# A change to a kernel

A Trainium2 kernel in raw Bass. Each change is traced through the code before it is run; then its result is given, and at the end why.

## The inputs

From the reference program:

~~~python
kernel_name = 'mk_xattn_ffn_d1_seqx_r4_8d5bec'
~~~

The reference program's inputs, by name, type and shape:

~~~text
x: float32 [64, 128, 256]
ctx_768: float32 [64, 128, 192]
L0_xattn_Wq: float32 [256, 1024]
L0_xattn_Wk: float32 [192, 1024]
L0_xattn_Wv: float32 [192, 1024]
L0_xattn_Wo: float32 [1024, 256]
L0_xattn_bo: float32 [256]
L0_xattn_q_down: float32 [256, 32]
L0_xattn_q_up: float32 [32, 1024]
L0_xattn_q_alpha: float32 [1]
L0_xattn_k_down: float32 [192, 32]
L0_xattn_k_up: float32 [32, 1024]
L0_xattn_k_alpha: float32 [1]
L0_xattn_v_down: float32 [192, 32]
L0_xattn_v_up: float32 [32, 1024]
L0_xattn_v_alpha: float32 [1]
L0_xattn_o_down: float32 [1024, 32]
L0_xattn_o_up: float32 [32, 256]
L0_xattn_o_alpha: float32 [1]
L0_xattn_Wk_ipa: float32 [192, 1024]
L0_xattn_Wv_ipa: float32 [192, 1024]
L0_ffn_w1: float32 [1024, 256]
L0_ffn_conv_w: float32 [1024, 1, 3]
L0_ffn_conv_b: float32 [1024]
L0_ffn_w2: float32 [256, 1024]
~~~

## The kernel

This version passes the check below. Parts that the changes do not touch are left out, as marked.

~~~python
from contextlib import ExitStack
import concourse.bass as bass
from concourse import mybir
F32 = mybir.dt.float32
F32R = mybir.dt.float32r
BF16 = mybir.dt.bfloat16
ALU = mybir.AluOpType
ACT = mybir.ActivationFunctionType
AX = mybir.AxisListType
P = 128
SEQS, TOK, DM = 64, 128, 256
CD = 192
HEADS, DH = 16, 64
ID = HEADS * DH
RANK = 32
IPA = 4
ORG = TOK - IPA
HID = 1024
NB = 4
GROUPS = SEQS // NB
T = NB * TOK
PAIRS = HEADS // 2
QUADS = HEADS // 4
CHUNKS = QUADS * NB
HALVES = 2 * CHUNKS
CT = HID // P
LN_EPS = 1e-5
CLIP = 1e-5
MAGIC = 12582912.0
UNITS = 2 + 6 * QUADS
U_Q, U_K, U_V = (0, 3), (1, 4), (2, 5)
N_STATS, N_VAR, N_POW, N_NORM = 0, 2, 3, 5
N_XT = 8
N_CSPLIT = 10
N_Q, N_K, N_V = (10, 14), (11, 15), (13, 16)
N_QUAD = (0, 8, 16, 23)
PROJECT_HALVES = N_V[1] + N_QUAD[-1] + 2
M_X2 = (4, 6)
M_STATS = 7
M_POW, M_NORM = 8, 9
M_QT, M_BC1 = 12, 13
M_F1 = 14
M_HMAX = M_F1 + 11
M_HT, M_BC2 = M_HMAX + 4, M_HMAX + 5
M_Q2 = M_HMAX + 6
M_F2 = (M_Q2 + 3, M_Q2 + 5)
FINISH_HALVES = M_F2[1] + 2
class At:
    def __init__(self, off, reg=None, lo=None, hi=None):
        self.off, self.reg = off, reg
        self.lo, self.hi = (off, off) if reg is None else (lo, hi)
    def shift(self, k):
        return At(self.off + k, self.reg, self.lo + k, self.hi + k)
    def exists(self, first=0):
        return self.lo >= first and self.hi < GROUPS
    def count(self, per, k):
        return per * self.off + k if self.reg is None else self.reg * per + (per * self.off + k)
def chunk_at(g, s):
    return (g.shift(-1), s + CHUNKS) if s < 0 else (g, s)
def quad_at(n):
    return N_QUAD.index(n) if n in N_QUAD else None
def need(eng, sem, value):
    if isinstance(value, int) and value <= 0:
        return
    eng.wait_ge(sem, value)
def run_groups(eng, steps):
    for g in (0, 1):
        for n in range(HALVES):
            steps(At(g), n)
    with eng.Fori(2, GROUPS - 1) as reg:
        for n in range(HALVES):
            steps(At(0, reg, 2, GROUPS - 2), n)
    for g in (GROUPS - 1, GROUPS, GROUPS + 1):
        for n in range(HALVES):
            steps(At(g), n)
def program(nc, x, ctxT, cipaT, Wq, Wk, Wv, Wo, bo, q_downT, q_up, k_downT, k_up, v_downT, v_up, o_downT, o_up,
            alphas, Wk_ipa, Wv_ipa, w1T, conv_w, conv_b, w2T, out):
    with ExitStack() as ctx:
        def sb(name, shape, dt=F32):
            return ctx.enter_context(nc.sbuf_tensor(name, shape, dt))
        def sem(name):
            return ctx.enter_context(nc.semaphore(name))
        WQ = [sb(f"WQ{i}", [P, 2, ID], F32R) for i in "hl"]
        WK = [sb(f"WK{i}", [P, ID], F32R) for i in "hl"]
        WKR = [sb(f"WKR{i}", [P, ID], F32R) for i in "hl"]
        WV = [sb(f"WV{i}", [P, ID], F32R) for i in "hl"]
        WVR = [sb(f"WVR{i}", [P, ID], F32R) for i in "hl"]
        WO = sb("WO", [P, PAIRS, DM])
        W1 = sb("W1", [P, 2, HID], BF16)
        W2 = sb("W2", [P, CT, DM], BF16)
        KIPA = sb("KIPA", [P, PAIRS, SEQS * IPA])
        BO = sb("BO", [P, DM])
        CW = sb("CW", [P, CT, 3])
        CB = sb("CB", [P, CT])
        WD = sb("WD", [P, 2])
        IDF = sb("IDF", [P, P])
        IDB = sb("IDB", [P, P], BF16)
        ONES = sb("ONES", [P, P])
        HALF = sb("HALF", [P, NB])
        XIN = sb("XIN", [P, NB, DM])
        CRAW = sb("CRAW", [P, T])
        RRAW = sb("RRAW", [P, T])
        XT = [sb(f"XT{i}", [P, 2, T], F32R) for i in "hl"]
        CTH = [sb(f"CT{i}", [P, T], F32R) for i in "hl"]
        CTR = sb("CTR", [P, T], F32R)
        QM = sb("QM", [P, PAIRS, 2, T])
        KT = sb("KT", [P, PAIRS, NB, TOK])
        V = sb("V", [P, NB, ID])
        SM = [sb(f"SM{i}", [P, 4, TOK]) for i in range(2)]
        PT = sb("PT", [P, 4, TOK])
        OT = [sb(f"OT{i}", [P, 2, TOK]) for i in range(2)]
        MX = [sb(f"MX{i}", [P, 8]) for i in range(2)]
        SU = [sb(f"SU{i}", [P, 8]) for i in range(2)]
        RC = [sb(f"RC{i}", [P, 8]) for i in range(2)]
        XRES = sb("XRES", [P, NB, DM])
        X2 = sb("X2", [P, NB, DM])
        Q1T = sb("Q1T", [P, 2, T], BF16)
        BC = sb("BC", [P, T])
        GB = [sb(f"GB{i}", [P, NB, TOK]) for i in range(4)]
        H = sb("H", [P, CT, T])
        BS = [sb(f"BS{i}", [P, NB, 6]) for i in range(2)]
        MV = [sb(f"MV{i}", [P, NB, 2]) for i in range(2)]
        VE = [sb(f"VE{i}", [P, NB]) for i in range(2)]
        RS = [sb(f"RS{i}", [P, NB]) for i in range(2)]
        AM = [sb(f"AM{i}", [P, NB]) for i in range(2)]
        AR = [sb(f"AR{i}", [P, NB]) for i in range(2)]
        AS = [sb(f"AS{i}", [P, NB]) for i in range(2)]
        AD = [sb(f"AD{i}", [P, NB]) for i in range(2)]
        SMALL = sb("SMALL", [P, 8])
        IDLE = [sb(f"IDLE{i}", [P, QUADS + 1]) for i in range(2)]
# ... lines 131 to 133 left out
        OUTT = H[:, 0:NB, T // 2:T]
        DIAG, HM = GB[0], GB[1]
        PS = ctx.enter_context(nc.psum_tensor("PS", [P, 8, 512], F32))
        psS = PS[:, 0, :].rearrange("p (h k) -> p h k", h=4)
        psT = PS[:, 1, :].rearrange("p (h k) -> p h k", h=4)
        psO = PS[:, 2, 0:2 * TOK].rearrange("p (a k) -> p a k", a=2)
        psY = [PS[:, 3 + i, :].rearrange("p (b d) -> p b d", b=2) for i in range(2)]
        psU = [PS[:, 5 + i, :] for i in range(2)]
# ... lines 142 to 158 left out
        vipa_in = [sem(f"vipa_in{q}") for q in range(QUADS)]
        s_full, max_done, sub_done, exp_done, sum_done, rec_done, p_done = (
            sem(n) for n in ("s_full", "max_done", "sub_done", "exp_done", "sum_done", "rec_done", "p_done"))
        t_full, pt_done, o_full, ot_done, y_done = (sem(n) for n in ("t_full", "pt_done", "o_full", "ot_done", "y_done"))
        xres_in, xres_done, x2_done = sem("xres_in"), sem("xres_done"), sem("x2_done")
# ... lines 164 to 170 left out
        hm_done, ht_full = sem("hm_done"), sem("ht_full")
# ... lines 172 to 174 left out
        vipa_dram = nc.dram_tensor("v_ipa_rows", [SEQS * IPA, ID], F32, kind="Internal").ap()
# ... lines 176 to 198 left out
        DU_O = len(du)
        DU_N = DU_O + 4
# ... lines 201 to 206 left out
        def _(sp):
            def rows(t, r, src):
                return sp.dma_start(t[0:r, :], src)
            sp.wait_ge(factors_zero, 1)
            for t, src in ((q_dn_t, q_downT), (k_dn_t[:, 0:CD], k_downT), (v_dn_t[:, 0:CD], v_downT),
                           (k_dn_t[:, CD:256], k_downT[:, P:CD]), (v_dn_t[:, CD:256], v_downT[:, P:CD]),
                           (q_up_t, q_up), (k_up_t, k_up), (v_up_t, v_up), (o_dn_t, o_downT), (o_up_t, o_up)):
                rows(t, RANK, src).then_inc(small_in, 16)
            sp.dma_start(SMALL[:, 0:4], alphas.broadcast_to([P, 4])).then_inc(small_in, 16)
            sp.dma_start(BO[:], bo.broadcast_to([P, DM])).then_inc(small_in, 16)
            sp.dma_start(CW[:], conv_w).then_inc(small_in, 16)
            sp.dma_start(CB[:], conv_b).then_inc(small_in, 16)
# ... lines 219 to 232 left out
            def seqs(t, g):
                v = t.rearrange("(g b) t d -> g t b d", b=NB)
                return v[g.off if g.reg is None else g.reg + g.off]
# ... lines 236 to 251 left out
            def attend(g, n):
                if n == 12 and g.exists():
                    need(sp, x2_done, g.count(2, 0))
                    sp.dma_start(XRES[:], seqs(x, g)).then_inc(xres_in, 16)
            def finish(g, n):
                if n == FINISH_HALVES - 1:
                    sp.wait_ge(fin_done, g.count(2, 2))
                    sp.dma_start(seqs(out, g), OUTT).then_inc(out_done, 16)
            for n in range(PROJECT_HALVES):
                project(At(0), n)
            def steps(g, n):
                attend(g, n)
                if g.exists(1):
                    project(g, n + HALVES)
                if g.shift(1).exists(1):
                    project(g.shift(1), n)
                if g.shift(-2).exists():
                    finish(g.shift(-2), n + HALVES)
                if g.shift(-1).exists():
                    finish(g.shift(-1), n)
# ... lines 272 to 274 left out
        def _(pe):
            mm = pe.matmul
            pe.wait_ge(small_in, 14 * 16)
            for i in range(DU_N):
                need(pe, du_used, i - 4)
                bank = PS[:, i % 5, :]
                if i < DU_O:
                    dn, k, up, c, _, _ = du[i]
                    mm(bank, dn[:, P * k:P * k + P], up[:, 512 * c:512 * c + 512], start=True, stop=True).then_inc(du_full, 1)
                else:
                    for a in range(2):
                        k = 2 * (i - DU_O) + a
                        m = mm(bank[:, DM * a:DM * a + DM], o_dn_t[:, P * k:P * k + P], o_up_t, start=True, stop=True)
                    m.then_inc(du_full, 1)
            pe.wait_ge(wsum, 2)
            mm(PS[:, 5, 0:2], ONES[:], SMALL[:, 4:6], start=True, stop=True).then_inc(wsum_all, 1)
            pe.wait_ge(w_in[4], 6 * 16)
            for i in range(12):
                need(pe, kv_used, i - 1)
                bank = PS[:, 6 + i % 2, :]
                if i < PAIRS:
                    mm(bank[:, 0:256], wki_raw[:, P * i:P * i + P], ci_t, start=True, stop=False)
                    mm(bank[:, 0:256], wkir_raw[0:64, P * i:P * i + P], cir_t[0:64, :], start=False, stop=True).then_inc(kv_full, 1)
                else:
                    a, c = divmod(i - PAIRS, 2)
                    mm(bank, ci_t[:, P * a:P * a + P], wvi_raw[:, 512 * c:512 * c + 512], start=True, stop=False)
                    mm(bank, cir_t[0:64, P * a:P * a + P], wvir_raw[0:64, 512 * c:512 * c + 512], start=False, stop=True).then_inc(kv_full, 1)
            def unit(g, u):
                need(pe, unit_free[u % 2], g.count(UNITS // 2, u // 2))
                return psU[u % 2]
            def project(g, n):
                if n in (N_XT, N_XT + 1):
# ... lines 307 to 309 left out
                    for b in range(NB):
                        m = pe.transpose(bank[:, TOK * b:TOK * b + TOK], XIN[:, b, P * k:P * k + P], IDF[:])
                    m.then_inc(unit_full, 1)
                for a in range(2):
                    q = quad_at(n - N_Q[a])
                    if q is not None:
# ... lines 316 to 319 left out
                        parts = [(w, xt, k) for k in range(2) for w, xt in ((0, 0), (0, 1), (1, 0))]
                        for i, (w, xt, k) in enumerate(parts):
                            m = mm(bank, WQ[w][:, k, P * tile:P * tile + P], XT[xt][:, k, :], start=(i == 0), stop=(i == 5))
                        m.then_inc(unit_full, 1)
                    q = quad_at(n - N_K[a])
                    if q is not None:
# ... lines 326 to 328 left out
                        parts = [(WK[0], CTH[0]), (WK[0], CTH[1]), (WK[1], CTH[0]), (WKR[0], CTR), (WKR[1], CTR)]
                        for i, (w, c) in enumerate(parts):
                            m = mm(bank, w[:, tile], c[:], start=(i == 0), stop=(i == 4))
                        m.then_inc(unit_full, 1)
                    q = quad_at(n - N_V[a])
                    if q is not None:
# ... lines 335 to 337 left out
                        for b in range(2):
                            tok = slice(TOK * (2 * a + b), TOK * (2 * a + b) + TOK)
                            for i, (c, w) in enumerate(parts):
                                m = mm(bank[:, 256 * b:256 * b + 256], c[:, tok], w[:, cols], start=(i == 0), stop=(i == 4))
                        m.then_inc(unit_full, 1)
            def attend(g, n):
                s, half = divmod(n, 2)
                if half == 0:
                    gc, c = chunk_at(g, s - 2)
                    if gc.exists():
                        pe.wait_ge(p_done, gc.count(CHUNKS, c + 1))
                        for h in range(4):
                            m = pe.transpose(psT[:, h, :], SM[c % 2][:, h, :], IDF[:])
                        m.then_inc(t_full, 1)
                    if g.exists():
                        q, b = divmod(s, NB)
                        if b == 0:
                            u = 2 + 6 * q
                            pe.wait_ge(unit_free[0], g.count(UNITS // 2, (u + U_K[1]) // 2 + 1))
                            pe.wait_ge(unit_free[1], g.count(UNITS // 2, (u + U_Q[1]) // 2 + 1))
                            pe.wait_ge(kipa_in, g.count(QUADS, q + 1))
                        need(pe, sub_done, g.count(CHUNKS, s))
                        for h in range(4):
                            m = mm(psS[:, h, :], QM[:, 2 * q + h // 2, h % 2, TOK * b:TOK * b + TOK],
                                   KT[:, 2 * q + h // 2, b, :], start=True, stop=True)
                        m.then_inc(s_full, 1)
                    gc, c = chunk_at(g, s - 3)
                    if gc.exists():
                        q, b = divmod(c, NB)
                        pe.wait_ge(ot_done, gc.count(CHUNKS, c + 1))
                        if q == 0 and b % 2 == 0:
                            need(pe, x2_done, gc.count(2, b // 2 - 1))
                        for a in range(2):
                            m = mm(psY[b // 2][:, b % 2, :], OT[c % 2][:, a, :], WO[:, 2 * q + a, :],
                                   start=(q == 0 and a == 0 and b % 2 == 0), stop=(q == QUADS - 1 and a == 1),
                                   skip_group_check=True)
                        m.then_inc(y_done, 1)
                else:
                    gc, c = chunk_at(g, s - 2)
                    if gc.exists():
                        q, b = divmod(c, NB)
                        pe.wait_ge(pt_done, gc.count(CHUNKS, c + 1))
                        need(pe, ot_done, gc.count(CHUNKS, c))
                        if b == 0:
                            u = 2 + 6 * q
                            pe.wait_ge(unit_free[0], gc.count(UNITS // 2, (u + U_V[0]) // 2 + 1))
                            pe.wait_ge(unit_free[1], gc.count(UNITS // 2, (u + U_V[1]) // 2 + 1))
                            pe.wait_ge(vipa_in[q], gc.count(16, 16))
                        for h in range(4):
                            r = DH * (h % 2)
                            m = mm(psO[r:r + DH, h // 2, :], V[:, b, DH * (4 * q + h):DH * (4 * q + h) + DH],
                                   PT[:, h, :], start=True, stop=True)
                        m.then_inc(o_full, 1)
            def finish(g, n):
                if n == M_QT:
                    pe.wait_ge(q1_done, g.count(1, 1))
                    need(pe, fin_done, g.count(2, 0))
                    bank = psF.bitcast(BF16).rearrange("p (k b t) -> p k b t", k=2, b=NB)
                    for k in range(2):
                        for b in range(NB):
                            m = pe.transpose(bank[:, k, b, :], Q1[:, b, P * k:P * k + P], IDB[:])
                    m.then_inc(q1t_full, 1)
                if n == M_BC1:
                    pe.wait_ge(diag_done, g.count(2, 1))
                    pe.wait_ge(q1t_done, g.count(1, 1))
                    mm(psF, ONES[:], DIAG[:].rearrange("p b t -> p (b t)"), start=True, stop=True).then_inc(bc_full, 1)
                j = n - M_F1
                if 0 <= j < CT:
                    if j == 0:
                        pe.wait_ge(bc_done, g.count(2, 1))
                    else:
                        pe.wait_ge(g_done, g.count(CT, j))
                    for k in range(2):
                        m = mm(psF, W1[:, k, P * j:P * j + P], Q1T[:, k, :], start=(k == 0), stop=(k == 1))
                    m.then_inc(f1_full, 1)
                if n == M_HT:
                    pe.wait_ge(hm_done, g.count(NB, NB))
                    for b in range(NB):
                        m = pe.transpose(psF[:, TOK * b:TOK * b + TOK], HM[:, b, :], IDF[:])
                    m.then_inc(ht_full, 1)
                if n == M_BC2:
                    pe.wait_ge(diag_done, g.count(2, 2))
                    mm(psF, ONES[:], DIAG[:].rearrange("p b t -> p (b t)"), start=True, stop=True).then_inc(bc_full, 1)
                for c in range(2):
                    if n == M_F2[c]:
                        if c == 0:
                            pe.wait_ge(q2_done, g.count(CT, CT))
                        else:
                            pe.wait_ge(fin_done, g.count(2, 1))
                        for b in range(2):
                            tok = slice(TOK * (2 * c + b), TOK * (2 * c + b) + TOK)
                            for j in range(CT):
                                m = mm(psF[:, DM * b:DM * b + DM], Q2[j][:, tok], W2[:, j, :], start=(j == 0), stop=(j == CT - 1))
                        m.then_inc(f2_full, 1)
# ... lines 432 to 440 left out
            def steps(g, n):
                attend(g, n)
                if g.exists(1):
                    project(g, n + HALVES)
                if g.shift(1).exists(1):
                    project(g.shift(1), n)
                if g.shift(-2).exists():
                    finish(g.shift(-2), n + HALVES)
                if g.shift(-1).exists():
                    finish(g.shift(-1), n)
            run_groups(pe, steps)
        @block.scalar
        def _(act):
            for i, (raw, high, _, factor) in enumerate(splits):
                act.wait_ge(du_used, du_of_split[i])
                act.activation(high, raw, ACT.Identity, scale=factor).then_inc(w_high, 1)
            for i in range(12):
                act.wait_ge(kv_full, i + 1)
                bank = PS[:, 6 + i % 2, :]
                if i < PAIRS:
                    act.activation(KIPA[:, i, :], bank[:, 0:256], ACT.Identity).then_inc(kv_used, 1)
                else:
                    a, c = divmod(i - PAIRS, 2)
                    act.activation(vi_t[:, a, 512 * c:512 * c + 512], bank, ACT.Identity).then_inc(kv_used, 1)
            def project(g, n):
# ... lines 466 to 469 left out
                for a in range(2):
# ... lines 471 to 477 left out
                    if q is not None:
                        u = 2 + 6 * q + U_K[a]
                        act.wait_ge(unit_full, g.count(UNITS, u + 1))
                        act.activation(KT[:, 2 * q + a, :, 0:ORG], psU[u % 2].rearrange("p (b t) -> p b t", b=NB)[:, :, 0:ORG],
                                       ACT.Identity).then_inc(unit_free[u % 2], 1)
            def attend(g, n, half_of):
                s = n // 2
                gc, c = chunk_at(g, s - 2)
                if half_of == "pt" and gc.exists():
                    act.wait_ge(t_full, gc.count(CHUNKS, c + 1))
                    act.activation(PT[:], psT, ACT.Identity).then_inc(pt_done, 1)
                if half_of == "ot" and gc.exists():
                    act.wait_ge(o_full, gc.count(CHUNKS, c + 1))
                    act.activation(OT[c % 2][:], psO, ACT.Identity).then_inc(ot_done, 1)
                if half_of == "exp" and g.exists():
                    act.wait_ge(sub_done, g.count(CHUNKS, s + 1))
                    act.activation(SM[s % 2][:], SM[s % 2][:], ACT.Exp).then_inc(exp_done, 1)
            def finish(g, n):
                if n == M_QT + 1:
                    act.wait_ge(q1t_full, g.count(1, 1))
                    act.activation(Q1T[:].rearrange("p k t -> p (k t)"), psF.bitcast(BF16), ACT.Identity).then_inc(q1t_done, 1)
                for c, m in enumerate((M_BC1 + 1, M_BC2 + 1)):
                    if n == m:
                        act.wait_ge(bc_full, g.count(2, c + 1))
                        if c == 0:
                            need(act, q2_scaled, g.count(CT, 0))
                        else:
                            act.wait_ge(g_done, g.count(CT, CT))
                        act.activation(BC[:], psF, ACT.Identity).then_inc(bc_done, 1)
                j = n - M_F1 - 1
                if 0 <= j < CT:
                    act.wait_ge(g_done, g.count(CT, j + 1))
                    if j < NB:
                        need(act, out_done, g.count(16, 0))
                    act.activation(H[:, j, :].rearrange("p (b t) -> p b t", b=NB), GB[j % 4][:], ACT.Identity,
                                   bias=CB[:, j:j + 1], scale=CW[:, j, 1:2]).then_inc(t1_done, 1)
                j = n - M_F1 - 3
                if 0 <= j < CT:
                    act.wait_ge(t3_done, g.count(CT, j + 1))
                    act.activation(GB[j % 4][:], H[:, j, :].rearrange("p (b t) -> p b t", b=NB), ACT.Tanh,
                                   scale=0.5).then_inc(th_done, 1)
            for n in range(PROJECT_HALVES):
                if n == N_Q[0]:
                    act.wait_ge(zeroed, 2)
                project(At(0), n)
            act.wait_ge(small_in, 14 * 16)
            def steps(g, n):
                if n % 2 == 0:
                    attend(g, n, "pt")
                if g.exists(1):
                    project(g, n + HALVES)
                if g.shift(1).exists(1):
                    project(g.shift(1), n)
                if g.shift(-2).exists():
                    finish(g.shift(-2), n + HALVES)
                if g.shift(-1).exists():
                    finish(g.shift(-1), n)
                attend(g, n, "ot" if n % 2 else "exp")
            run_groups(act, steps)
        @block.vector
        def _(dve):
# ... lines 539 to 549 left out
            def low_part(i):
                raw, high, lo_, factor = splits[i]
                dve.wait_ge(w_high, i + 1)
                dve.scalar_tensor_tensor(out=lo_, in0=raw, scalar=factor, in1=high.bitcast(F32),
                                         op0=ALU.mult, op1=ALU.subtract).then_inc(w_low, 1)
            for i in range(DU_N):
                dve.wait_ge(du_full, i + 1)
                bank = PS[:, i % 5, :]
                if i < DU_O:
                    raw, k = du[i][4], du[i][5]
                else:
                    a = 2 * (i - DU_O)
                    raw, k, bank = WO[:, a:a + 2, :], 3, bank.rearrange("p (a n) -> p a n", a=2)
                dve.scalar_tensor_tensor(out=raw, in0=bank, scalar=SMALL[:, k:k + 1], in1=raw,
                                         op0=ALU.mult, op1=ALU.add).then_inc(du_used, 1)
                while low < len(splits) and du_of_split[low] + 3 <= i:
                    low_part(low)
# ... lines 567 to 570 left out
            dve.wait_ge(w_in[3], 32)
            for i, raw in enumerate((w1_raw, w2_raw)):
                dve.tensor_reduce(SMALL[:, 4 + i:5 + i], raw, AX.X, ALU.add, apply_absolute_value=True).then_inc(wsum, 1)
            dve.wait_ge(wsum_all, 1)
            dve.tensor_scalar(WD[:], PS[:, 5, 0:2], 1.0 / (HID * DM), CLIP, ALU.mult, ALU.max).then_inc(wscale, 1)
            dve.wait_ge(wscale, 1)
            dve.reciprocal(SMALL[:, 6:8], WD[:]).then_inc(wscale, 1)
            dve.wait_ge(wscale, 2)
            for i, raw in enumerate((w1_raw, w2_raw)):
                dve.tensor_scalar(raw, raw, SMALL[:, 6 + i:7 + i], MAGIC, ALU.mult, ALU.add).then_inc(wq_steps, 1)
            for i, raw in enumerate((w1_raw, w2_raw)):
                dve.wait_ge(wq_steps, 2 + i)
                dve.tensor_scalar(raw, raw, MAGIC, 1.0, ALU.subtract, ALU.min).then_inc(wq_steps, 1)
            for i, (raw, w) in enumerate(((w1_raw, W1), (w2_raw, W2))):
                dve.wait_ge(wq_steps, 4 + i)
                dve.tensor_scalar(w[:].rearrange("p a n -> p (a n)"), raw, -1.0, None, ALU.max).then_inc(wscale, 1)
            dve.wait_ge(wscale, 4)
            dve.memset(QM[0:64, :, 1, :], 0.0).then_inc(zeroed, 1)
            dve.memset(QM[64:128, :, 0, :], 0.0).then_inc(zeroed, 1)
            dve.wait_ge(kv_used, 12)
            def stats(g, i, src, b):
                dve.bn_stats(BS[i][:, b, :], src[:, b, :])
            def variance(g, i, stats_sem, mv_sem, var_sem):
                dve.wait_ge(stats_sem, g.count(1, 1))
                dve.memset(IDLE[0][:, i:i + 1], 0.0)
                for b in range(NB):
                    m = dve.bn_aggr(MV[i][:, b, :], BS[i][:, b, :])
                m.then_inc(mv_sem, 1)
                dve.wait_ge(mv_sem, g.count(1, 1))
                dve.tensor_scalar(VE[i][:], MV[i][:, :, 1], LN_EPS, None, ALU.add).then_inc(var_sem, 1)
            def normalise(i, dst, src):
                for b in range(NB):
                    m = dve.tensor_scalar(dst[:, b, :], src[:, b, :], MV[i][:, b, 0:1], RS[i][:, b:b + 1],
                                          ALU.subtract, ALU.mult)
                return m
            def scales(g, i, clip, levels, worth):
                step = lambda k: dve.wait_ge(quant[i], g.count(4, k))
                step(1)
                dve.tensor_scalar(AM[i][:], AR[i][:], clip, None, ALU.max).then_inc(quant[i], 1)
                step(2)
                dve.tensor_scalar(AD[i][:], AM[i][:], worth, WD[:, i:i + 1], ALU.mult, ALU.mult)
# ... lines 612 to 615 left out
                for b in range(NB):
                    m = dve.tensor_scalar(DIAG[:, b, :], IDF[:], (AD if i == 0 else AS)[i][:, b:b + 1], None, ALU.mult)
                m.then_inc(diag_done, 1)
            def project(g, n):
# ... lines 620 to 628 left out
                if n == N_NORM:
                    dve.wait_ge(ln1_rstd, g.count(1, 1))
                    normalise(0, XIN, XIN).then_inc(ln1_done, 1)
                if n in (N_XT + 1, N_XT + 2):
                    k = n - N_XT - 1
                    dve.wait_ge(unit_full, g.count(UNITS, k + 1))
                    dve.wait_ge(xt_high, g.count(2, k + 1))
                    dve.tensor_tensor(XT[1][:, k, :], psU[k], XT[0][:, k, :].bitcast(F32), ALU.subtract).then_inc(unit_free[k], 1)
                for a in range(2):
                    q = quad_at(n - N_V[a] - 1)
                    if q is not None:
                        u = 2 + 6 * q + U_V[a]
                        dve.wait_ge(unit_full, g.count(UNITS, u + 1))
                        dve.tensor_copy(V[0:ORG, 2 * a:2 * a + 2, 256 * q:256 * q + 256],
                                        psU[u % 2][0:ORG, :].rearrange("p (b n) -> p b n", b=2)).then_inc(unit_free[u % 2], 1)
            def two(t, width=4):
                return t[:, :, 0:ORG], t[:, :, ORG:TOK]
            def attend(g, s):
                gc, c = chunk_at(g, s - 1)
                if g.exists():
                    dve.wait_ge(s_full, g.count(CHUNKS, s + 1))
                    for i, part in enumerate(two(psS)):
                        m = dve.tensor_reduce(MX[s % 2][:, 4 * i:4 * i + 4], part, AX.X, ALU.max)
                    m.then_inc(max_done, 1)
                if gc.exists():
                    dve.wait_ge(exp_done, gc.count(CHUNKS, c + 1))
                    for i, part in enumerate(two(SM[c % 2])):
                        m = dve.tensor_reduce(SU[c % 2][:, 4 * i:4 * i + 4], part, AX.X, ALU.add)
                    m.then_inc(sum_done, 1)
                if g.exists():
                    dve.wait_ge(max_done, g.count(CHUNKS, s + 1))
                    for i, (dst, part) in enumerate(zip(two(SM[s % 2]), two(psS))):
                        shape = [P, 4, (ORG, IPA)[i]]
                        m = dve.tensor_tensor(dst, part, MX[s % 2][:, 4 * i:4 * i + 4].unsqueeze(2).broadcast_to(shape), ALU.subtract)
                    m.then_inc(sub_done, 1)
                if gc.exists():
                    dve.wait_ge(sum_done, gc.count(CHUNKS, c + 1))
                    dve.reciprocal(RC[c % 2][:], SU[c % 2][:]).then_inc(rec_done, 1)
            def finish(g, n):
                for c in range(2):
                    if n == M_F2[c] + 1:
                        dve.wait_ge(f2_full, g.count(2, c + 1))
                        for b in range(2 * c, 2 * c + 2):
                            m = dve.scalar_tensor_tensor(out=OUTT[:, b, :], in0=psF[:, DM * (b % 2):DM * (b % 2) + DM],
                                                         scalar=AD[1][:, b:b + 1], in1=X2[:, b, :], op0=ALU.mult, op1=ALU.add)
                        m.then_inc(fin_done, 1)
                for c in range(2):
                    if n == M_X2[c]:
                        dve.wait_ge(y_done, g.count(CHUNKS, CHUNKS - 2 + 2 * c))
                        dve.wait_ge(xres_done, g.count(1, 1))
                        need(dve, fin_done, g.count(2, c - 1))
                        dve.tensor_tensor(X2[:, 2 * c:2 * c + 2, :], psY[c], XRES[:, 2 * c:2 * c + 2, :], ALU.add).then_inc(x2_done, 1)
                if n == M_STATS:
                    dve.wait_ge(x2_done, g.count(2, 2))
                    for b in range(NB):
                        m = dve.bn_stats(BS[1][:, b, :], X2[:, b, :])
                    m.then_inc(ln2_stats, 1)
                    variance(g, 1, ln2_stats, ln2_mv, ln2_var)
                if n == M_NORM:
                    dve.wait_ge(ln2_rstd, g.count(1, 1))
                    normalise(1, XN2, X2).then_inc(ln2_done, 1)
                    dve.wait_ge(ln2_done, g.count(1, 1))
                    dve.tensor_reduce(AR[0][:], XN2, AX.X, ALU.max, apply_absolute_value=True).then_inc(quant[0], 1)
                if n == M_NORM + 1:
                    need(dve, h_done, g.count(CT, 0))
                    scales(g, 0, CLIP, 127.0, 1.0 / 127.0)
                    for b in range(NB):
                        m = dve.tensor_scalar(XN2[:, b, :], XN2[:, b, :], AS[0][:, b:b + 1], MAGIC, ALU.mult, ALU.add)
                    m.then_inc(q1_scaled, 1)
                    dve.wait_ge(q1_scaled, g.count(1, 1))
                    dve.tensor_scalar(Q1, XN2, MAGIC, None, ALU.subtract).then_inc(q1_done, 1)
                j = n - M_F1 - 3
                if 0 <= j < CT:
                    dve.wait_ge(th_done, g.count(CT, j + 1))
                    y = H[:, j, :].rearrange("p (b t) -> p b t", b=NB)
                    dve.scalar_tensor_tensor(out=y, in0=GB[j % 4][:], scalar=1.0, in1=y, op0=ALU.add, op1=ALU.mult).then_inc(h_done, 1)
                j = n - M_F1 - 2
                if 0 <= j < CT:
                    dve.wait_ge(t2_done, g.count(CT, j + 1))
                    y = H[:, j, :].rearrange("p (b t) -> p b t", b=NB)
                    dve.scalar_tensor_tensor(out=y[:, :, 0:TOK - 1], in0=GB[j % 4][:, :, 1:TOK], scalar=CW[:, j, 2:3],
                                              in1=y[:, :, 0:TOK - 1], op0=ALU.mult, op1=ALU.add).then_inc(t3_done, 1)
                j = n - M_F1 - 1
                if 0 <= j < CT:
                    dve.wait_ge(t1_done, g.count(CT, j + 1))
                    y = H[:, j, :].rearrange("p (b t) -> p b t", b=NB)
                    dve.scalar_tensor_tensor(out=y[:, :, 1:TOK], in0=GB[j % 4][:, :, 0:TOK - 1], scalar=CW[:, j, 0:1],
                                             in1=y[:, :, 1:TOK], op0=ALU.mult, op1=ALU.add).then_inc(t2_done, 1)
                j = n - M_F1
                if 0 <= j < CT:
                    dve.wait_ge(f1_full, g.count(CT, j + 1))
                    if j == 0:
                        dve.wait_ge(bc_done, g.count(2, 1))
                    if j >= 4:
                        dve.wait_ge(h_done, g.count(CT, j - 3))
                    dve.tensor_tensor(GB[j % 4][:].rearrange("p b t -> p (b t)"), psF, BC[:], ALU.mult).then_inc(g_done, 1)
                b = n - M_HMAX
                if 0 <= b < NB:
                    if b == 0:
                        dve.wait_ge(h_done, g.count(CT, CT))
                    dve.tensor_reduce(HM[:, b, :], H[:, :, TOK * b:TOK * b + TOK].rearrange("p j t -> p t j"), AX.X, ALU.max,
                                      apply_absolute_value=True).then_inc(hm_done, 1)
                if n == M_HT:
                    dve.wait_ge(ht_full, g.count(1, 1))
                    dve.tensor_reduce(AR[1][:], psF.rearrange("p (b c) -> p b c", b=NB), AX.X, ALU.max).then_inc(quant[1], 1)
                    scales(g, 1, 2 * CLIP, 127.0, 1.0 / 254.0)
                for j in range(CT):
                    if n == M_Q2 + j // 3:
                        dve.wait_ge(q2_scaled, g.count(CT, j + 1))
                        dve.tensor_scalar(Q2[j], GB[j % 4][:].rearrange("p b t -> p (b t)"), MAGIC, MAGIC,
                                          ALU.add, ALU.subtract).then_inc(q2_done, 1)
            for n in range(PROJECT_HALVES):
                project(At(0), n)
            def steps(g, n):
                if n % 2 == 0:
                    attend(g, n // 2)
                if g.shift(-2).exists():
                    finish(g.shift(-2), n + HALVES)
                if g.exists(1):
                    project(g, n + HALVES)
                if g.shift(1).exists(1):
                    project(g.shift(1), n)
                if g.shift(-1).exists():
                    finish(g.shift(-1), n)
            run_groups(dve, steps)
        @block.gpsimd
        def _(pool):
# ... lines 756 to 762 left out
            def carrier(g, i):
                if g.reg is not None:
                    pool.tensor_tensor(IDLE[1][:, i:i + 1], HALF[:, 0:1], HALF[:, 0:1], ALU.add)
            def project(g, n):
                if n == N_POW:
                    pool.wait_ge(ln1_var, g.count(1, 1))
                    pool.tensor_tensor(RS[0][:], VE[0][:], HALF[:], ALU.pow).then_inc(ln1_rstd, 1)
                if n == N_CSPLIT:
                    pool.wait_ge(c_in, g.count(48, 48))
                    need(pool, unit_full, g.count(UNITS, 0))
                    carrier(g, QUADS)
                    pool.tensor_copy(CTH[0][:], CRAW[:])
                    pool.tensor_copy(CTR[:], RRAW[:]).then_inc(c_high, 1)
                    pool.wait_ge(c_high, g.count(1, 1))
                    pool.tensor_tensor(CTH[1][:], CRAW[:], CTH[0][:].bitcast(F32), ALU.subtract).then_inc(c_low, 1)
                    pool.wait_ge(c_low, g.count(1, 1))
                    pool.tensor_tensor(CTR[64:128, :], RRAW[64:128, :], CTR[64:128, :].bitcast(F32), ALU.subtract).then_inc(c_split, 1)
                    pool.wait_ge(c_split, g.count(1, 1))
                q = quad_at(n - N_V[0])
                if q is not None:
                    need(pool, s_full, g.count(CHUNKS, 4 * q + NB - CHUNKS))
                    carrier(g, q)
                    src = KIPA[:, 2 * q:2 * q + 2, bass.ds(g.count(NB * IPA, 0), NB * IPA)]
                    pool.tensor_copy(KT[:, 2 * q:2 * q + 2, :, ORG:TOK],
                                     src.rearrange("p a (b j) -> p a b j", b=NB)).then_inc(kipa_in, 1)
            def attend(g, n):
                s, half = divmod(n, 2)
                gc, c = chunk_at(g, s - 1)
                if half == 1 and gc.exists():
                    pool.wait_ge(rec_done, gc.count(CHUNKS, c + 1))
                    for i, part in enumerate((SM[c % 2][:, :, 0:ORG], SM[c % 2][:, :, ORG:TOK])):
                        shape = [P, 4, (ORG, IPA)[i]]
                        m = pool.tensor_tensor(part, part, RC[c % 2][:, 4 * i:4 * i + 4].unsqueeze(2).broadcast_to(shape), ALU.mult)
                    m.then_inc(p_done, 1)
                if n == 16 and g.exists():
                    pool.wait_ge(xres_in, g.count(16, 16))
                    pool.tensor_tensor(XRES[:], XRES[:], BO[:].unsqueeze(1).broadcast_to([P, NB, DM]), ALU.add).then_inc(xres_done, 1)
            def finish(g, n):
                if n == M_POW:
                    pool.wait_ge(ln2_var, g.count(1, 1))
                    pool.tensor_tensor(RS[1][:], VE[1][:], HALF[:], ALU.pow).then_inc(ln2_rstd, 1)
                for j in range(CT):
                    if n == M_Q2 + j // 3:
                        pool.wait_ge(bc_done, g.count(2, 2))
                        if j >= 4:
                            pool.wait_ge(q2_done, g.count(CT, j - 3))
                        pool.tensor_tensor(GB[j % 4][:].rearrange("p b t -> p (b t)"), H[:, j, :], BC[:], ALU.mult).then_inc(q2_scaled, 1)
# ... lines 810 to 815 left out
            def steps(g, n):
                if g.shift(-2).exists():
                    finish(g.shift(-2), n + HALVES)
                if g.exists(1):
                    project(g, n + HALVES)
                attend(g, n)
                if g.shift(1).exists(1):
                    project(g.shift(1), n)
                if g.shift(-1).exists():
                    finish(g.shift(-1), n)
            run_groups(pool, steps)
def kernel(**inputs):
# ... lines 828 to 833 left out
    arrays = {
        "x": w["x"],
        "ctxT": ctx.reshape(GROUPS, NB, TOK, CD).transpose(0, 3, 1, 2).reshape(GROUPS, CD, T),
        "cipaT": ctx[:, ORG:, :].transpose(2, 0, 1).reshape(CD, SEQS * IPA),
        "Wq": w["Wq"], "Wk": w["Wk"], "Wv": w["Wv"], "Wo": w["Wo"], "bo": w["bo"].reshape(1, DM),
# ... lines 839 to 846 left out
    for name, v in arrays.items():
        v = np.ascontiguousarray(v)
        feeds[f"in_{name}"] = v
        args.append(nc.dram_tensor(f"in_{name}", v.shape, mybir.dt.from_np(v.dtype), kind="ExternalInput").ap())
    args.append(nc.dram_tensor("out_y", (SEQS, TOK, DM), F32, kind="ExternalOutput").ap())
# ... lines 852 to 855 left out
~~~

## The check

Each version is built for the chip and then run in the instruction-level simulator with its race detector on. The run must end, and the outputs must be finite and agree with the reference within bounds. A version can fail by a data race, a semaphore race, a deadlock, NaN or inf, wrong values, a read of memory that it has not written, or a refusal by the build. The simulator fills memory that was never written with NaN and refuses most reads of bytes that still belong to an earlier tile.

## Change 1, to the kernel above

~~~diff
--- before.py
+++ after.py
@@ -40,7 +40,8 @@
 M_POW, M_NORM = 8, 9
 M_QT, M_BC1 = 12, 13
 M_F1 = 14
-M_HMAX = M_F1 + 11
+M_TILE = (0, 1, 3, 4, 6, 7, 9, 10)
+M_HMAX = M_F1 + M_TILE[-1] + 4
 M_HT, M_BC2 = M_HMAX + 4, M_HMAX + 5
 M_Q2 = M_HMAX + 6
 M_F2 = (M_Q2 + 3, M_Q2 + 5)
@@ -59,6 +60,8 @@
     return (g.shift(-1), s + CHUNKS) if s < 0 else (g, s)
 def quad_at(n):
     return N_QUAD.index(n) if n in N_QUAD else None
+def tile_at(n):
+    return M_TILE.index(n) if n in M_TILE else -1
 def need(eng, sem, value):
     if isinstance(value, int) and value <= 0:
         return
@@ -356,7 +359,7 @@
                             pe.wait_ge(unit_free[0], g.count(UNITS // 2, (u + U_K[1]) // 2 + 1))
                             pe.wait_ge(unit_free[1], g.count(UNITS // 2, (u + U_Q[1]) // 2 + 1))
                             pe.wait_ge(kipa_in, g.count(QUADS, q + 1))
-                        need(pe, sub_done, g.count(CHUNKS, s))
+                        need(pe, exp_done, g.count(CHUNKS, s))
                         for h in range(4):
                             m = mm(psS[:, h, :], QM[:, 2 * q + h // 2, h % 2, TOK * b:TOK * b + TOK],
                                    KT[:, 2 * q + h // 2, b, :], start=True, stop=True)
@@ -401,7 +404,7 @@
                     pe.wait_ge(diag_done, g.count(2, 1))
                     pe.wait_ge(q1t_done, g.count(1, 1))
                     mm(psF, ONES[:], DIAG[:].rearrange("p b t -> p (b t)"), start=True, stop=True).then_inc(bc_full, 1)
-                j = n - M_F1
+                j = tile_at(n - M_F1)
                 if 0 <= j < CT:
                     if j == 0:
                         pe.wait_ge(bc_done, g.count(2, 1))
@@ -490,8 +493,12 @@
                     act.wait_ge(o_full, gc.count(CHUNKS, c + 1))
                     act.activation(OT[c % 2][:], psO, ACT.Identity).then_inc(ot_done, 1)
                 if half_of == "exp" and g.exists():
+                    act.wait_ge(max_done, g.count(CHUNKS, s + 1))
+                    for h in range(4):
+                        act.activation(SM[s % 2][:, h, 0:ORG], psS[:, h, 0:ORG], ACT.Exp, bias=MX[s % 2][:, h:h + 1],
+                                       accum_out=SU[s % 2][:, h:h + 1])
                     act.wait_ge(sub_done, g.count(CHUNKS, s + 1))
-                    act.activation(SM[s % 2][:], SM[s % 2][:], ACT.Exp).then_inc(exp_done, 1)
+                    act.activation(SM[s % 2][:, :, ORG:TOK], SM[s % 2][:, :, ORG:TOK], ACT.Exp).then_inc(exp_done, 1)
             def finish(g, n):
                 if n == M_QT + 1:
                     act.wait_ge(q1t_full, g.count(1, 1))
@@ -504,14 +511,14 @@
                         else:
                             act.wait_ge(g_done, g.count(CT, CT))
                         act.activation(BC[:], psF, ACT.Identity).then_inc(bc_done, 1)
-                j = n - M_F1 - 1
+                j = tile_at(n - M_F1 - 1)
                 if 0 <= j < CT:
                     act.wait_ge(g_done, g.count(CT, j + 1))
                     if j < NB:
                         need(act, out_done, g.count(16, 0))
                     act.activation(H[:, j, :].rearrange("p (b t) -> p b t", b=NB), GB[j % 4][:], ACT.Identity,
                                    bias=CB[:, j:j + 1], scale=CW[:, j, 1:2]).then_inc(t1_done, 1)
-                j = n - M_F1 - 3
+                j = tile_at(n - M_F1 - 3)
                 if 0 <= j < CT:
                     act.wait_ge(t3_done, g.count(CT, j + 1))
                     act.activation(GB[j % 4][:], H[:, j, :].rearrange("p (b t) -> p b t", b=NB), ACT.Tanh,
@@ -641,26 +648,22 @@
                         dve.wait_ge(unit_full, g.count(UNITS, u + 1))
                         dve.tensor_copy(V[0:ORG, 2 * a:2 * a + 2, 256 * q:256 * q + 256],
                                         psU[u % 2][0:ORG, :].rearrange("p (b n) -> p b n", b=2)).then_inc(unit_free[u % 2], 1)
-            def two(t, width=4):
+            def two(t):
                 return t[:, :, 0:ORG], t[:, :, ORG:TOK]
             def attend(g, s):
                 gc, c = chunk_at(g, s - 1)
                 if g.exists():
                     dve.wait_ge(s_full, g.count(CHUNKS, s + 1))
                     for i, part in enumerate(two(psS)):
-                        m = dve.tensor_reduce(MX[s % 2][:, 4 * i:4 * i + 4], part, AX.X, ALU.max)
+                        m = dve.tensor_reduce(MX[s % 2][:, 4 * i:4 * i + 4], part, AX.X, ALU.max, negate=True)
                     m.then_inc(max_done, 1)
                 if gc.exists():
                     dve.wait_ge(exp_done, gc.count(CHUNKS, c + 1))
-                    for i, part in enumerate(two(SM[c % 2])):
-                        m = dve.tensor_reduce(SU[c % 2][:, 4 * i:4 * i + 4], part, AX.X, ALU.add)
-                    m.then_inc(sum_done, 1)
+                    dve.tensor_reduce(SU[c % 2][:, 4:8], SM[c % 2][:, :, ORG:TOK], AX.X, ALU.add).then_inc(sum_done, 1)
                 if g.exists():
                     dve.wait_ge(max_done, g.count(CHUNKS, s + 1))
-                    for i, (dst, part) in enumerate(zip(two(SM[s % 2]), two(psS))):
-                        shape = [P, 4, (ORG, IPA)[i]]
-                        m = dve.tensor_tensor(dst, part, MX[s % 2][:, 4 * i:4 * i + 4].unsqueeze(2).broadcast_to(shape), ALU.subtract)
-                    m.then_inc(sub_done, 1)
+                    dve.tensor_tensor(SM[s % 2][:, :, ORG:TOK], psS[:, :, ORG:TOK],
+                                      MX[s % 2][:, 4:8].unsqueeze(2).broadcast_to([P, 4, IPA]), ALU.add).then_inc(sub_done, 1)
                 if gc.exists():
                     dve.wait_ge(sum_done, gc.count(CHUNKS, c + 1))
                     dve.reciprocal(RC[c % 2][:], SU[c % 2][:]).then_inc(rec_done, 1)
@@ -697,24 +700,24 @@
                     m.then_inc(q1_scaled, 1)
                     dve.wait_ge(q1_scaled, g.count(1, 1))
                     dve.tensor_scalar(Q1, XN2, MAGIC, None, ALU.subtract).then_inc(q1_done, 1)
-                j = n - M_F1 - 3
+                j = tile_at(n - M_F1 - 3)
                 if 0 <= j < CT:
                     dve.wait_ge(th_done, g.count(CT, j + 1))
                     y = H[:, j, :].rearrange("p (b t) -> p b t", b=NB)
                     dve.scalar_tensor_tensor(out=y, in0=GB[j % 4][:], scalar=1.0, in1=y, op0=ALU.add, op1=ALU.mult).then_inc(h_done, 1)
-                j = n - M_F1 - 2
+                j = tile_at(n - M_F1 - 2)
                 if 0 <= j < CT:
                     dve.wait_ge(t2_done, g.count(CT, j + 1))
                     y = H[:, j, :].rearrange("p (b t) -> p b t", b=NB)
                     dve.scalar_tensor_tensor(out=y[:, :, 0:TOK - 1], in0=GB[j % 4][:, :, 1:TOK], scalar=CW[:, j, 2:3],
                                               in1=y[:, :, 0:TOK - 1], op0=ALU.mult, op1=ALU.add).then_inc(t3_done, 1)
-                j = n - M_F1 - 1
+                j = tile_at(n - M_F1 - 1)
                 if 0 <= j < CT:
                     dve.wait_ge(t1_done, g.count(CT, j + 1))
                     y = H[:, j, :].rearrange("p (b t) -> p b t", b=NB)
                     dve.scalar_tensor_tensor(out=y[:, :, 1:TOK], in0=GB[j % 4][:, :, 0:TOK - 1], scalar=CW[:, j, 0:1],
                                              in1=y[:, :, 1:TOK], op0=ALU.mult, op1=ALU.add).then_inc(t2_done, 1)
-                j = n - M_F1
+                j = tile_at(n - M_F1)
                 if 0 <= j < CT:
                     dve.wait_ge(f1_full, g.count(CT, j + 1))
                     if j == 0:
~~~

### Trace

1. The diff in order.
   - Constants: `M_TILE = (0, 1, 3, 4, 6, 7, 9, 10)` is new, `M_HMAX = M_F1 + M_TILE[-1] + 4`, and `M_HT`, `M_BC2`, `M_Q2`, `M_F2`, `FINISH_HALVES` follow from it.
   - `tile_at(n)` returns a tile index or -1.
   - PE `attend`: the wait before the score matmuls into psS (bank 0) moves from `sub_done` to `exp_done`.
   - PE `finish`: the F1 tile index comes from `tile_at`.
   - ACT `attend`: four Exp activations read psS, with bias MX and `accum_out` SU; one further Exp covers the IPA columns of SM.
   - ACT `finish`: two tile indices.
   - DVE `attend`: the max is negated, the sum covers the IPA columns only, and an add replaces the subtract.
   - DVE `finish`: four tile indices.

2. Constants, worked out. Before: M_HMAX = 14 + 11 = 25, M_Q2 = 31, M_F2 = (34, 36), FINISH_HALVES = 38. After: M_HMAX = 14 + 10 + 4 = 28, M_HT = 32, M_BC2 = 33, M_Q2 = 34, M_F2 = (37, 39), FINISH_HALVES = 41. With HALVES = 2 * 16 = 32, halves 32 to 40 run in the next trip through `finish(g.shift(-2), n + HALVES)`, at n = 0 to 8. `M_X2 = (4, 6)` is unchanged.

3. `tile_at` chain. Tile j starts at offset M_TILE[j]; t1/t2 run at +1, t3 and tanh/h at +2 and +3. Offsets 2, 5 and 8 give -1, which `0 <= j < CT` drops. Buffer reuse: j = 4 at offset 6 needs `h_done` 1, made at offset 3. j = 5 at 7 needs 2, made at 4. j = 7 at 10 needs 4, made at 4 + 3 = 7. The last h is at 13, or half 27, and M_HMAX is 28. All producers come first on the DVE queue, so the tile pipeline itself holds.

4. The softmax values. MX now holds -max. ACT computes exp(1 * psS + MX), and SU[:, h] receives the sum along the free dimension, 124 columns per head. The IPA part adds MX, is exponentiated, and is summed by DVE into SU[:, 4:8]. The reciprocal covers all eight columns. The arithmetic equals the old softmax. A [P, 1] bias and an accumulator output are legal for ACTIVATE, as the Trainium skill on ScalarE states.

5. Are the new reads ordered after their writes? MX is ready at `max_done` s + 1, which ACT waits for. SU[:, 0:4] precedes the final Exp carrying `exp_done` on ScalarE's queue, which the Trainium skill's PSUM page calls strict FIFO, and DVE waits `exp_done` before the reciprocal. For reuse two chunks on, DVE's reciprocal of chunk s - 2 is issued in `attend(g, s - 1)`, before the reduce that signals `max_done` for s. psS is rewritten by PE only after `exp_done` for s, which also comes after `sub_done` on ACT. These edges hold.

6. Can ACT and DVE touch bank 0 together? After `max_done`, ACT reads `psS[:, h, 0:ORG]` while DVE reads `psS[:, :, ORG:TOK]` for the add. No wait orders the two. Both are reads of disjoint columns, so no data are lost in the ordering sense. The Trainium skill's PSUM page does say that ScalarE and VectorE reads of one bank and quadrant at once raise a collision on the chip. Whether the simulator's race detector counts a pair of reads is not shown, so this remains a possible competing failure.

7. Does PE's new wait close a cycle? At n = 2s PE needs `exp_done` for chunk s - 1. ACT issues that at n = 2(s - 1), after waiting `max_done` and `sub_done` for s - 1. DVE gives both in `attend` at the same half from `s_full`, and before `sub_done` it also waits `exp_done` for s - 2. The chain goes backward through chunks and ends.

8. Who frees X2 for the next group, now that the F2 halves moved? DVE `finish` at M_X2[c] does `need(dve, fin_done, g.count(2, c - 1))`. The only printed increment of `fin_done` is also on DVE, under `if n == M_F2[c] + 1`. The new halves are 38 and 40, which land at n = 6 and n = 8 of the next trip. The waits are at n = 4 and n = 6 of that same trip.

9. Run by hand. Trip At(0) has no `finish`. In trip At(1), `finish(g.shift(-1), n)` is group 0: at n = 4 its count is 2 * 0 - 1 = -1 and `need` skips it. At n = 6 the count is 0, also skipped. Group 0 proceeds through n = 31, covering its halves up to 31.

10. The first `Fori` trip has reg = 2. There `g.shift(-1)` has off -1, so `count(2, -1)` is reg * 2 + (-2 - 1) = 1: group 1 at n = 4 waits for `fin_done >= 1`. Group 0 is `g.shift(-2)`, and its first `fin_done` needs n + 32 = 38, that is n = 6 of this same trip. The DVE `steps` code emits n = 4 before n = 6, and the engine's queue is in order. So DVE waits at n = 4 for an increment that stands later in its own stream.

11. Could the value be reached otherwise? In trip 2 at n = 0 to 4 the printed halves of group 0 are 32 to 36: the scales, Q2 and nothing on `fin_done`. Unseen lines in Pool, PE and `scales` could in principle add one, but every printed reader counts exactly 2 per group (`sp.wait_ge(fin_done, g.count(2, 2))`), and DVE supplies both. Under the old constants the increments fell at n = 3 and n = 5, just ahead of the waits at 4 and 6, so the schedule was sound there. The move by three halves reverses it.

12. What follows from the stall: `x2_done` for group 1 never comes, so PE's Wo matmuls for the following group, which `need` it, cannot proceed. SP's store of group 0 waits for `fin_done` 2. No engine can release DVE.

13. Weighing. The DVE self-wait at trip reg = 2, n = 4 is certain on every schedule. The same-bank reads of step 6 come earlier in time, but count only if the detector treats two reads as a conflict. The softmax rewrite and the tile spacing otherwise close. The forecast is a hang: DVE waits for ever on `fin_done >= 1`.

Verdict before the run: it deadlocks (chance of passing: 3 in 100).

### Result

The version failed with a data race.

~~~text
PsumBankConflict: PSUM bank conflict (core 0): Activation READ(PS) and the earlier DVE READ(PS) both use PSUM bank 0, partitions 0-31, and nothing orders them: the earlier instruction is DVE instruction #66 and engine Activation is only synchronized with DVE instructions through #65.
Prior Instruction I-4217 : DVE TensorTensor wait:S[max_done]>=1 out=[dt.float32@SM0_set+124:[[512, 128], [128, 4], [1, 4]]] in=[dt.float32@PS_set+124:[[4096, 128], [128, 4], [1, 4]], dt.float32@MX0_set+4:[[8, 128], [1, 4], [0, 4]]] op=AluOpType.add  update:S[sub_done]++1
Current Instruction I-2982 : ACT Activation wait:S[max_done]>=1 out=[dt.float32@SM0_set:[[512, 128], [1, 124]], dt.float32@SU0_set:[[8, 128], [1, 1]]] in=[dt.float32@PS_set:[[4096, 128], [1, 124]], dt.float32@MX0_set:[[8, 128], [1, 1]], 1, 0] func=ActivationFunctionType.Exp 
~~~

## Trying a fix

Step 6 found it: after `max_done`, DVE #66 (I-4217, `psS` columns 124 to 127) and ACT I-2982 (columns 0 to 123) read bank 0 with ACT synchronized only through #65. ACT must wait for `sub_done` first. Steps 8 to 10 give the hidden `fin_done` stall; the X2 halves must follow.

~~~diff
--- before.py
+++ after.py
@@ -36,7 +36,7 @@
 N_QUAD = (0, 8, 16, 23)
 PROJECT_HALVES = N_V[1] + N_QUAD[-1] + 2
-M_X2 = (4, 6)
-M_STATS = 7
-M_POW, M_NORM = 8, 9
+M_X2 = (6, 8)
+M_STATS = 9
+M_POW, M_NORM = 10, 11
 M_QT, M_BC1 = 12, 13
 M_F1 = 14
@@ -494,9 +494,8 @@
                     act.activation(OT[c % 2][:], psO, ACT.Identity).then_inc(ot_done, 1)
                 if half_of == "exp" and g.exists():
-                    act.wait_ge(max_done, g.count(CHUNKS, s + 1))
+                    act.wait_ge(sub_done, g.count(CHUNKS, s + 1))
                     for h in range(4):
                         act.activation(SM[s % 2][:, h, 0:ORG], psS[:, h, 0:ORG], ACT.Exp, bias=MX[s % 2][:, h:h + 1],
                                        accum_out=SU[s % 2][:, h:h + 1])
-                    act.wait_ge(sub_done, g.count(CHUNKS, s + 1))
                     act.activation(SM[s % 2][:, :, ORG:TOK], SM[s % 2][:, :, ORG:TOK], ACT.Exp).then_inc(exp_done, 1)
             def finish(g, n):
~~~

`sub_done` follows the add and covers `MX`; PE's `exp_done` wait keeps the next scores out of bank 0. At n = 6 and 8 DVE emits the older group's `fin_done` before the X2 waits, and PE's Wo wait at n = 6 follows its score matmuls. Q1 is now made at n = 12, the half in which PE wants it, which still closes. Left-out aliases and waits tied to these halves are the main risk. Chance of passing: 81 in 100.

The patched version passed the check.

The run confirms that the two hunks together pass; the patched version was not run on a chip. Waiting for `sub_done` before the four Exps cures the fault. It gives up the overlap of ACT's score Exps with DVE's add. The `M_X2`, `M_STATS` and `M_POW` hunk was not tested alone, so the pass proves neither the hang nor the need for it. The forecast rightly left aliases in left-out lines open.

## Why change 1 failed

The rule that decides the case goes by bank and quadrant, not by column. The Trainium skill's page on PSUM says that a ScalarE read with a VectorE read there raises `PSUM_COLLISION`, disjoint columns included, with mostly wrong data for colliding readers. A run on the chip is therefore at risk whenever the two reads overlap in time. Before the change only DVE read `psS`, ACT's Exp worked on `SM` in SBUF, and PE's next write waited for `sub_done`.

The trace in hindsight. Step 6 found the exact pair, then left it open: "Whether the simulator's race detector counts a pair of reads is not shown". The check reports such a pair as a data race, and the PSUM page that the step cited includes reads against reads. Its remark that no data are lost "in the ordering sense" also sits badly with that page's account of wrong data.

Step 13 then ranked the hang first, although the read pair is already unordered at chunk 0 of group 0, and the DVE stall comes only at `reg` = 2, n = 4.

The hang of steps 8 to 12 survives a recount, but no run showed it. The patched version keeps the `fin_done` increments at n = 6 and 8 and moves the X2 waits to the same halves. DVE issues `finish(g.shift(-2), n + HALVES)` before `finish(g.shift(-1), n)`, so each increment now stands ahead of the wait that needs it.

To carry over. When a change moves a PSUM read to a second engine, check that a semaphore orders it against every access by the other engine to that bank and quadrant, reads and disjoint columns included. Rank such a pair by the first chunk in which it occurs, before a stall that needs later trips.
